# A change to a kernel

A Trainium2 kernel in raw Bass. Each change is traced through the code before it is run; then its result is given, and at the end why.

## The inputs

From the reference program:

~~~python
kernel_name = 'mk_prb_d1_jaxref_r8_0e0523'
~~~

The reference program's inputs, by name, type and shape:

~~~text
L0_attn_x: float32 [32, 256, 128]
L0_attn_Wq: float32 [128, 128]
L0_attn_bq: float32 [128]
L0_attn_Wk: float32 [128, 128]
L0_attn_bk: float32 [128]
L0_attn_Wv: float32 [128, 128]
L0_attn_bv: float32 [128]
L0_attn_Wl: float32 [128, 128]
L0_attn_bl: float32 [128]
L0_attn_Wo: float32 [128, 128]
L0_attn_bo: float32 [128]
L0_ffn_gate_w: float32 [128, 8]
L0_ffn_gate_b: float32 [8]
L0_ffn_w1: float32 [8, 128, 512]
L0_ffn_b1: float32 [8, 512]
L0_ffn_w2: float32 [8, 512, 128]
L0_ffn_b2: float32 [8, 128]
L0_ffn_ln_g: float32 [128]
L0_ffn_ln_b: float32 [128]
~~~

## The kernel

This version passes the check below. Parts that the changes do not touch are left out, as marked.

~~~python
from contextlib import ExitStack
import numpy as np
import concourse.bass as bass
from concourse import mybir
from concourse.alu_op_type import AluOpType as ALU
F32 = mybir.dt.float32
F32R = mybir.dt.float32r
ACT = mybir.ActivationFunctionType
AX = mybir.AxisListType
P = 128
D = 128
SEQ = 256
BLK = 512
T = BLK // P
H = 16
HD = D // H
PL = H // 4
E = 8
FF = 512
FC = FF // P
NCH = E * FC
EPS = 1e-5
TEMP = 0.9
SCALE = 1.0 / float(np.sqrt(HD))
RING = 10
HRING = 4
LAG = 8
PSLOTS = 2
UNITS = H
MAX0 = 11
NORM_AT = 4
WO_AT = 8
MT_AT = 28
DOWN_AT = (-1, -1, -1, 1, 3, 5, 7, 9)
GT_AT = 1
ACCT_AT = 11
def build(nc, x, wq, bq, wk, bk, wv, bv, wl, wlp, bl, blp, wo, bo, gate_w, gate_b, w1, b1t, w2, b2t,
          ln_g, ln_b, out):
    NB = x.shape[0] * x.shape[1] // BLK
    x_blk = x.rearrange("(b s) (p u) d -> b p s (u d)", s=2, u=2)
    out_blk = out.rearrange("(b s) (p u) d -> b p s (u d)", s=2, u=2)
    with ExitStack() as ctx:
        def sb(name, shape, dt=F32):
            return ctx.enter_context(nc.sbuf_tensor(name, shape, dt))
        def ps(name, shape):
            return ctx.enter_context(nc.psum_tensor(name, shape, F32))
        def sem(name):
            return ctx.enter_context(nc.semaphore(name))
        q_dram = nc.dram_tensor("q_dram", [4, 24, PL, BLK], F32).ap()
        k_dram = nc.dram_tensor("k_dram", [4, 24, PL, BLK], F32).ap()
        m_dram = nc.dram_tensor("m_dram", [4, PL, BLK], F32).ap()
        g_dram = nc.dram_tensor("g_dram", [E, BLK], F32).ap()
        o_dram = nc.dram_tensor("o_dram", [4, 16, PL, BLK], F32).ap()
        w1_hi, w1_lo = sb("w1_hi", [P, NCH, P], F32R), sb("w1_lo", [P, NCH, P], F32R)
        w2_hi, w2_lo = sb("w2_hi", [P, NCH, P], F32R), sb("w2_lo", [P, NCH, P], F32R)
        wq_hi, wq_lo = sb("wq_hi", [P, D], F32R), sb("wq_lo", [P, D], F32R)
        wk_hi, wk_lo = sb("wk_hi", [P, D], F32R), sb("wk_lo", [P, D], F32R)
# ... lines 58 to 60 left out
        cols = sb("cols", [P, 4])
# ... lines 62 to 67 left out
        lng_bc = sb("lng_bc", [P, D])
        ident = sb("ident", [P, P])
        gw_raw = sb("gw_raw", [P, E])
        before = sb("before", [P, E, E])
# ... lines 72 to 75 left out
        xn = sb("xn", [P, T, D])
        xT_next = sb("xT_next", [P, 2, BLK], F32R)
        xT = sb("xT", [P, 2, BLK], F32R)
        qf, kf = sb("qf", [P, BLK]), sb("kf", [P, BLK])
        Qs, Ks = sb("Qs", [P, PL, BLK], F32R), sb("Ks", [P, PL, BLK], F32R)
        V1 = sb("V1", [P, T, H, 2 * HD])
        mx = sb("mx", [P, T, H])
        mT = sb("mT", [H, BLK], F32R)
        prob = sb("prob", [P, PSLOTS, 2, BLK])
        o_sb = sb("o_sb", [P, PL, BLK])
        q_hl, k_hl = prob[:, 0].bitcast(F32R), prob[:, 1].bitcast(F32R)
        num, den = sb("num", [P, BLK]), sb("den", [P, BLK])
        xres, base = sb("xres", [P, T, D]), sb("base", [P, T, D])
        z, gexp, gate = sb("z", [P, T, E]), sb("gexp", [P, T, E]), sb("gate", [P, T, E])
# ... lines 90 to 92 left out
        G = sb("G", [P, E, BLK])
        h = sb("h", [P, HRING, BLK])
        h_hi, h_lo = sb("h_hi", [P, RING, BLK], F32R), sb("h_lo", [P, RING, BLK], F32R)
        y_g, accT = sb("y_g", [P, BLK]), sb("accT", [P, BLK])
        stats2, mv2, vare2, rstd2 = sb("stats2", [P, T, 6]), sb("mv2", [P, T, 2]), sb("vare2", [P, T]), sb("rstd2", [P, T])
        fin = sb("fin", [P, T, D])
        up_ps = ps("up_ps", [P, 2, BLK])
        y_ps = ps("y_ps", [P, 2, BLK])
        s_ps = ps("s_ps", [P, 2, 2, BLK])
        a_ps, b_ps = s_ps[:, 1, 0, :], s_ps[:, 1, 1, :]
        accT_ps, xT_ps = y_ps[:, 0, :], y_ps[:, 1, :]
        w_in = sem("w_in")
        stage_in = [sem("stage_in0"), sem("stage_in1")]
        stage_used = sem("stage_used")
# ... lines 107 to 116 left out
        xT_ps_ready = sem("xT_ps_ready")
        xT_step = sem("xT_step")
        qkvg_ps = sem("qkvg_ps")
        qk_out = sem("qk_out")
        qk_split = sem("qk_split")
        v_ready = sem("v_ready")
        z_step = sem("z_step")
        keep_step = sem("keep_step")
        qk_stored = sem("qk_stored")
        qk_loaded = sem("qk_loaded")
        scores_ready = sem("scores_ready")
        max_done = sem("max_done")
        mT_ps_ready = sem("mT_ps_ready")
        mT_ready = sem("mT_ready")
        m_stored = sem("m_stored")
        m_loaded = sem("m_loaded")
        exp_done = sem("exp_done")
        av_done = sem("av_done")
        o_out = sem("o_out")
        o_stored = sem("o_stored")
# ... lines 137 to 139 left out
        base_ready = sem("base_ready")
# ... lines 141 to 149 left out
        lo_done = sem("lo_done")
# ... lines 151 to 153 left out
        ln2_step = sem("ln2_step")
        rstd2_ready = sem("rstd2_ready")
        fin_step = sem("fin_step")
        out_done = sem("out_done")
        W_SMALL = 16 * 18
        LN1, LN2, ZST, KEEP, GST, NORM = 3, 4, 3, 6, 4, 2
        ACC = 2 * E
        def unit(n):
            return n // 4, n % 2 * 2, n // 2 % 2
        def has_max_unit(n):
            return MAX0 <= n < MAX0 + UNITS
# ... lines 165 to 169 left out
        def _(sp):
# ... lines 171 to 177 left out
            sp.dma_start(x_sb[:, :, :].rearrange("p (s u) d -> p s (u d)", s=2), x_blk[0]).then_inc(x_in, 16)
            for n in range(2):
                sp.dma_start(G[:, 4 * n:4 * n + 4, :], halves[n]).then_inc(stage_in[n], 16)
            def block_moves(b, first, x_next):
                s = (lambda v: v) if isinstance(b, int) else sp.snap
                w_split, w_qks, w_max = s(b * 4 + 4), s(b * 96 + 96), s(b + 1)
                w_16, w_prev_max = s(b * 16 + 16), s(b * 2 * UNITS)
                w_olast, w_o4 = s(b * 4 + 4), s(b * 64 + 64)
                w_acc, w_up, w_xt = s(b * ACC), s(b * NCH), s(b * 2 + 2)
                sp.wait_ge(qk_split, w_split)
                for dram, src in ((q_dram, (0, 0, 1)), (k_dram, (0, 1, 0))):
                    t = q_hl if dram is q_dram else k_hl
                    for c in range(3):
                        sp.dma_start(dram[:, 8 * c:8 * c + 8, :, :].rearrange("j r g n -> (r g) j n"),
                                     t[:, src[c], :].bitcast(F32)).then_inc(qk_stored, 16)
                sp.wait_ge(qk_stored, w_qks)
                if not first:
                    sp.wait_ge(scores_ready, w_prev_max)
                for j in range(4):
                    sp.dma_start(Qs[32 * j:32 * j + 24, :, :].bitcast(F32), q_dram[j]).then_inc(qk_loaded, 16)
                    sp.dma_start(Ks[32 * j:32 * j + 24, :, :].bitcast(F32), k_dram[j]).then_inc(qk_loaded, 16)
                sp.wait_ge(mT_ready, w_max)
                sp.dma_start(m_dram.rearrange("j g n -> (j g) n"), mT[:, :].bitcast(F32)).then_inc(m_stored, 16)
                sp.wait_ge(m_stored, w_16)
# ... lines 202 to 213 left out
                if not first:
                    sp.wait_ge(acc_step, w_acc)
                sp.dma_start(G[:, :, :], g_dram.partition_broadcast(P)).then_inc(g_loaded, 16)
                sp.wait_ge(o_out, w_olast)
                for j in range(4):
                    sp.dma_start(o_dram[j], o_sb[32 * j:32 * j + 16, :, :]).then_inc(o_stored, 16)
                sp.wait_ge(o_stored, w_o4)
                sp.dma_start(num[:, :], o_dram[:, 0:8, :, :].rearrange("j r g n -> (r g) j n")).then_inc(o_loaded, 16)
                sp.dma_start(den[:, :], o_dram[:, 8:16, :, :].rearrange("j r g n -> (r g) j n")).then_inc(o_loaded, 16)
            block_moves(0, True, x_blk[1])
            with sp.Fori(0, NB - 2) as i:
                block_moves(i + 1, False, x_blk[2:NB][i])
            block_moves(NB - 1, False, x_blk[NB - 1])
        @block.gpsimd
        def _(pool):
            nc.gpsimd.memset(ident[:, :], 0.0)
# ... lines 230 to 237 left out
            def rstd_of(b):
                pool.wait_ge(ln1_step, b * LN1 + 3)
                nc.gpsimd.tensor_tensor(rstd[:, :], vare[:, :], half[:, :], ALU.pow).then_inc(rstd_ready, 1)
# ... lines 241 to 252 left out
            def rstd2_of(b):
                pool.wait_ge(ln2_step, b * LN2 + 3)
                nc.gpsimd.tensor_tensor(rstd2[:, :], vare2[:, :], half[:, :], ALU.pow).then_inc(rstd2_ready, 1)
            pool.sem_inc(out_done, 16)
            pool.wait_ge(small_ready, 1)
            rstd_of(0)
            residual(0, True)
# ... lines 260 to 264 left out
                        residual(i + 1, False)
                rstd_of(i + 2)
                rstd2_of(i)
            for n in range(NCH):
                low_part(NB - 1, n)
            rstd2_of(NB - 1)
        @block.scalar
        def _(act):
            act.wait_ge(small_ready, 1)
            def take_qk(b):
                act.wait_ge(qkvg_ps, b * 4 + 1)
                nc.scalar.activation(qf[:, :], a_ps[:, :], ACT.Identity, bias=cols[:, 0:1]).then_inc(qk_out, 1)
                act.wait_ge(qkvg_ps, b * 4 + 2)
                nc.scalar.activation(kf[:, :], b_ps[:, :], ACT.Identity, bias=cols[:, 3:4]).then_inc(qk_out, 1)
            def gate_exp(b):
                act.wait_ge(z_step, b * ZST + 2)
                nc.scalar.activation(gexp[:, :, :], z[:, :, :], ACT.Exp, scale=1.0 / TEMP).then_inc(gexp_ready, 1)
            def softmax_exp(b, n):
                act.wait_ge(scores_ready, b * 2 * UNITS + UNITS + n + 1)
                if n >= PSLOTS:
                    act.wait_ge(av_done, b * UNITS + n - PSLOTS + 1)
                nc.scalar.activation(prob[:, n % PSLOTS], s_ps[:, n % 2], ACT.Exp, scale=SCALE).then_inc(exp_done, 1)
            def gelu(b, n):
                act.wait_ge(up_done, b * NCH + n + 1)
                if n >= HRING:
                    act.wait_ge(lo_done, b * NCH + n - HRING + 1)
                nc.scalar.activation(h[:, n % HRING, :], up_ps[:, n % 2, :], ACT.Gelu, bias=b1_sb[:, n:n + 1]).then_inc(gelu_done, 1)
                if n >= RING:
                    act.wait_ge(down_done, b * NCH + n - RING + 1)
                nc.scalar.activation(h_hi[:, n % RING, :], up_ps[:, n % 2, :], ACT.Gelu, bias=b1_sb[:, n:n + 1]).then_inc(gelu_done, 1)
            def softmax_phase(b):
                gate_exp(b)
                for n in range(UNITS):
                    softmax_exp(b, n)
            def store_out(b):
                act.wait_ge(fin_step, b * 2 + 2)
                act.dma_start(out_blk[b], fin[:, :, :].rearrange("p (s u) d -> p s (u d)", s=2)).then_inc(out_done, 16)
            take_qk(0)
            for n in range(2):
                act.wait_ge(stage_used, n + 1)
                act.dma_start(G[:, 4 * n:4 * n + 4, :].rearrange("p a (b c) -> p (a b) c", c=P),
                              halves[2 + n]).then_inc(stage_in[n], 16)
            softmax_phase(0)
            with act.Fori(0, NB - 1) as i:
                for n in range(NCH):
                    gelu(i, n)
                    if n == 1:
                        take_qk(i + 1)
                softmax_phase(i + 1)
                store_out(i)
            for n in range(NCH):
                gelu(NB - 1, n)
            store_out(NB - 1)
            act.wait_ge(out_done, 16 * NB + 16)
        @block.vector
        def _(dve):
            def setup():
                count = [0]
                def step(ins):
                    count[0] += 1
                    ins.then_inc(dve_const, 1)
                def stepped():
                    dve.wait_ge(dve_const, count[0])
                nc.vector.memset(Ks[:, :, :].bitcast(F32), -1.0)
                nc.vector.memset(up_ps[:, :, :], 0.0)
                step(nc.vector.memset(V1[:, :, :, HD:2 * HD], 1.0))
                dve.wait_ge(w_in, W_SMALL)
# ... lines 332 to 371 left out
            def ln1_stats(b):
                dve.wait_ge(x_in, b * 16 + 16)
                norm_stats(b, lambda t: x_sb[:, t, :], stats, mv, vare, ln1_step, LN1)
            def ln1_apply(b):
                dve.wait_ge(rstd_ready, b + 1)
                for t in range(T):
                    last = nc.vector.tensor_scalar(xn[:, t, :], x_sb[:, t, :], mv[:, t, 0:1], rstd[:, t:t + 1],
                                                   ALU.subtract, ALU.mult)
                last.then_inc(xn_ready, 1)
            def take_xT(b, first):
                dve.wait_ge(xT_ps_ready, b + 1)
                if not first:
                    dve.wait_ge(xT_moved, b * 16)
                nc.vector.tensor_copy(xT_next[:, 0, :], xT_ps).then_inc(xT_step, 1)
                dve.wait_ge(xT_step, b * 2 + 1)
                nc.vector.tensor_tensor(xT_next[:, 1, :], xT_ps, xT_next[:, 0, :].bitcast(F32),
                                        ALU.subtract).then_inc(xT_step, 1)
            def split_qk(b):
                for m, (f, hl) in enumerate(((qf, q_hl), (kf, k_hl))):
                    dve.wait_ge(qk_out, b * 2 + m + 1)
                    nc.vector.tensor_copy(hl[:, 0, :], f[:, :]).then_inc(qk_split, 1)
                    dve.wait_ge(qk_split, b * 4 + 2 * m + 1)
                    nc.vector.tensor_tensor(hl[:, 1, :], f[:, :], hl[:, 0, :].bitcast(F32), ALU.subtract).then_inc(qk_split, 1)
            def take_v(b, first):
                dve.wait_ge(qkvg_ps, b * 4 + 3)
                nc.vector.tensor_tensor(V1[:, :, :, 0:HD], a_ps[:, :].rearrange("p (t h d) -> p t h d", t=T, h=H),
                                        v_bias[:, :].rearrange("p (h d) -> p h d", h=H).unsqueeze(1).broadcast_to((P, T, H, HD)),
                                        ALU.add).then_inc(v_ready, 1)
            def take_logits(b):
# ... lines 401 to 429 left out
            def take_mT(b, first):
                dve.wait_ge(mT_ps_ready, b + 1)
                if not first:
                    dve.wait_ge(m_stored, b * 16)
                nc.vector.tensor_copy(mT[:, :], a_ps[0:H, :]).then_inc(mT_ready, 1)
            def gates(b):
                dve.wait_ge(gexp_ready, b + 1)
                nc.vector.tensor_tensor(gexp[:, :, :], gexp[:, :, :], keep[:, :, :], ALU.mult).then_inc(gate_step, 1)
                dve.wait_ge(gate_step, b * GST + 1)
                nc.vector.tensor_reduce(gsum[:, :], gexp[:, :, :], axis=AX.X, op=ALU.add).then_inc(gate_step, 1)
                dve.wait_ge(gate_step, b * GST + 2)
                nc.vector.reciprocal(gsum[:, :], gsum[:, :]).then_inc(gate_step, 1)
                dve.wait_ge(gate_step, b * GST + 3)
                nc.vector.tensor_tensor(gate[:, :, :], gexp[:, :, :], gsum[:, :].unsqueeze(2).broadcast_to((P, T, E)),
                                        ALU.mult).then_inc(gate_step, 1)
            def take_gT(b, first):
                dve.wait_ge(gT_ps_ready, b + 1)
                if not first:
                    dve.wait_ge(g_stored, b * 16)
                nc.vector.tensor_copy(gT[:, :], up_ps[0:E, 1, :]).then_inc(gT_ready, 1)
            def take_o(b, g, first):
                dve.wait_ge(av_done, b * UNITS + 4 * g + 4)
                if g == 0 and not first:
                    dve.wait_ge(o_stored, b * 64)
                nc.vector.tensor_copy(o_sb[:, g, :], up_ps[:, g % 2, :]).then_inc(o_out, 1)
            def attn_norm(b):
                dve.wait_ge(o_loaded, b * 32 + 32)
                nc.vector.reciprocal(den[:, :], den[:, :]).then_inc(norm_step, 1)
                dve.wait_ge(norm_step, b * NORM + 1)
                nc.vector.tensor_tensor(num[:, :], num[:, :], den[:, :], ALU.mult).then_inc(norm_step, 1)
            def attn_add(b):
                dve.wait_ge(wo_ps_ready, b + 1)
                dve.wait_ge(xres_ready, b + 1)
                nc.vector.tensor_tensor(base[:, :, :], b_ps[:, :].rearrange("p (t d) -> p t d", t=T), xres[:, :, :],
                                        ALU.add).then_inc(base_ready, 1)
            def gate_y(b, e):
                if e == 0:
                    dve.wait_ge(g_loaded, b * 16 + 16)
                dve.wait_ge(down_done, b * NCH + FC * (e + 1))
                if e >= 2:
                    dve.wait_ge(acc_step, b * ACC + 2 * e - 1)
                dst = accT[:, :] if e == 0 else y_g[:, :]
                nc.vector.scalar_tensor_tensor(dst, y_ps[:, e % 2, :], b2_sb[:, e:e + 1], G[:, e, :], ALU.add, ALU.mult).then_inc(acc_step, 1)
            def add_y(b, e):
                if e == 0:
                    return
                dve.wait_ge(acc_step, b * ACC + 2 * e)
                nc.vector.tensor_tensor(accT[:, :], accT[:, :], y_g[:, :], ALU.add).then_inc(acc_step, 2 if e == E - 1 else 1)
            def ln2(b):
                dve.wait_ge(accT_ps_ready, b + 1)
                norm_stats(b, lambda t: accT_ps[:, t * D:(t + 1) * D], stats2, mv2, vare2, ln2_step, LN2)
                dve.wait_ge(rstd2_ready, b + 1)
                dve.wait_ge(out_done, b * 16 + 16)
                for t in range(T):
                    last = nc.vector.tensor_scalar(fin[:, t, :], accT_ps[:, t * D:(t + 1) * D], mv2[:, t, 0:1],
                                                   rstd2[:, t:t + 1], ALU.subtract, ALU.mult)
                last.then_inc(ln2_step, 1)
                dve.wait_ge(ln2_step, b * LN2 + 4)
                nc.vector.tensor_tensor(fin[:, :, :], fin[:, :, :], lng_bc[:, :].unsqueeze(1).broadcast_to((P, T, D)),
                                        ALU.mult).then_inc(fin_step, 1)
                dve.wait_ge(fin_step, b * 2 + 1)
                nc.vector.tensor_tensor(fin[:, :, :], fin[:, :, :], base[:, :, :], ALU.add).then_inc(fin_step, 1)
            setup()
            ln1_stats(0)
            ln1_apply(0)
# ... lines 495 to 504 left out
            take_gT(0, True)
            ln1_stats(1)
            ln1_apply(1)
            for g in range(PL):
                take_o(0, g, True)
            take_xT(1, False)
            with dve.Fori(0, NB - 1) as i:
                for n in range(NCH):
                    if n == 2:
                        split_qk(i + 1)
                    if n == 3:
                        take_v(i + 1, False)
                        take_logits(i + 1)
                    if n == NORM_AT:
# ... lines 519 to 529 left out
                gate_y(i, E - 3)
                add_y(i, E - 3)
                gates(i + 1)
                take_gT(i + 1, False)
                gate_y(i, E - 2)
                add_y(i, E - 2)
                take_o(i + 1, 0, False)
                ln1_stats(i + 2)
                ln1_apply(i + 2)
                take_o(i + 1, 1, False)
                gate_y(i, E - 1)
                add_y(i, E - 1)
                take_o(i + 1, 2, False)
                ln2(i)
                take_o(i + 1, 3, False)
                take_xT(i + 2, False)
            last_b = NB - 1
            attn_norm(last_b)
            attn_add(last_b)
            for e in range(E):
                gate_y(last_b, e)
                add_y(last_b, e)
            ln2(last_b)
        @block.tensor
        def _(pe):
            def split_product(dst, w_hi, w_lo, m_hi, m_lo, first=True, last=True):
                nc.tensor.matmul(dst, w_hi, m_hi, start=first, stop=False)
                nc.tensor.matmul(dst, w_lo, m_hi, start=False, stop=False)
                return nc.tensor.matmul(dst, w_hi, m_lo, start=False, stop=last)
# ... lines 559 to 566 left out
                nc.tensor.matmul(b_ps[:, 2 * D:3 * D], base[:, 0, :], xn[:, 3, :], start=True, stop=True)
                nc.tensor.matmul(b_ps[:, 3 * D:3 * D + 1], xres[:, 0, :], cols[:, 1:2], start=True, stop=True).then_inc(setup_pe, 1)
                pe.wait_ge(small_ready, 1)
            def make_xT(b, y_ps_used=None):
                if y_ps_used is not None:
                    pe.wait_ge(*y_ps_used)
                pe.wait_ge(xn_ready, b + 1)
                for t in range(T):
                    last = nc.tensor.transpose(xT_ps[:, t * P:(t + 1) * P], xn[:, t, :], ident[:, :])
                last.then_inc(xT_ps_ready, 1)
            def make_qk(b):
                pe.wait_ge(xT_step, b * 2 + 2)
                split_product(a_ps[:, :], wq_hi[:, :], wq_lo[:, :], xT_next[:, 0, :], xT_next[:, 1, :]).then_inc(qkvg_ps, 1)
                split_product(b_ps[:, :], wk_hi[:, :], wk_lo[:, :], xT_next[:, 0, :], xT_next[:, 1, :]).then_inc(qkvg_ps, 1)
            def make_v_logits(b):
                pe.wait_ge(qk_out, b * 2 + 1)
                for t in range(T):
                    tok = slice(t * P, (t + 1) * P)
                    last = split_product(a_ps[:, tok], xT_next[:, 0, tok], xT_next[:, 1, tok], wv_hi[:, :], wv_lo[:, :])
                last.then_inc(qkvg_ps, 1)
                pe.wait_ge(qk_out, b * 2 + 2)
                for t in range(T):
                    tok = slice(t * P, (t + 1) * P)
                    last = split_product(b_ps[:, t * E:(t + 1) * E], xT_next[:, 0, tok], xT_next[:, 1, tok], gw_hi[:, :], gw_lo[:, :])
                last.then_inc(qkvg_ps, 1)
            def max_scores(b, n, first):
                g, j, s = unit(n)
                if n == 0:
                    pe.wait_ge(qk_loaded, b * 128 + 128)
                if n == 1:
                    pe.wait_ge(v_ready, b + 1)
                    pe.wait_ge(*((z_step, 1) if first else (base_ready, b)))
                if n >= 2:
                    pe.wait_ge(max_done, b * UNITS + n - 1)
                for u in range(2):
# ... lines 602 to 607 left out
            def make_mT(b):
                pe.wait_ge(max_done, b * UNITS + UNITS)
                for t in range(T):
                    last = nc.tensor.transpose(a_ps[0:H, t * P:(t + 1) * P], mx[:, t, :], ident[:, :])
                last.then_inc(mT_ps_ready, 1)
            def soft_scores(b, n):
                g, j, s = unit(n)
# ... lines 615 to 643 left out
            def attn_out(b, b_ps_used):
                pe.wait_ge(norm_step, b * NORM + 2)
                pe.wait_ge(*b_ps_used)
                for t in range(T):
                    last = nc.tensor.matmul(b_ps[:, t * D:(t + 1) * D], num[:, t * P:(t + 1) * P], wo_sb[:, :],
                                            start=True, stop=True)
                last.then_inc(wo_ps_ready, 1)
            def up(b, n):
                if n == 0:
                    pe.wait_ge(xT_moved, b * 16 + 16)
                if n < 2:
                    pe.wait_ge(o_out, b * PL + PL - 1 + n)
                else:
                    pe.wait_ge(gelu_done, b * 2 * NCH + 2 * n - 2)
                split_product(up_ps[:, n % 2, :], w1_hi[:, n, :], w1_lo[:, n, :], xT[:, 0, :], xT[:, 1, :]).then_inc(up_done, 1)
            def down(b, n):
                e, c = n // FC, n % FC
                pe.wait_ge(lo_done, b * NCH + n + 1)
                if c == 0 and e >= 2:
                    pe.wait_ge(acc_step, b * ACC + max(1, 2 * (e - 2)))
                split_product(y_ps[:, e % 2, :], w2_hi[:, n, :], w2_lo[:, n, :], h_hi[:, n % RING, :], h_lo[:, n % RING, :],
                              first=c == 0, last=c == FC - 1).then_inc(down_done, 1)
            def make_accT(b):
                pe.wait_ge(acc_step, b * ACC + ACC)
                for t in range(T):
                    last = nc.tensor.transpose(accT_ps[:, t * D:(t + 1) * D], accT[:, t * P:(t + 1) * P], ident[:, :])
                last.then_inc(accT_ps_ready, 1)
            def softmax_phase(b, former=None):
                def deferred(n):
                    for m, at in enumerate(DOWN_AT):
                        if at == n and former is not None:
                            down(former, NCH - LAG + m)
# ... lines 676 to 684 left out
                    deferred(n)
                    if former is not None and n == ACCT_AT:
                        make_accT(former)
                make_xT(b + 1, None if former is None else (ln2_step, former * LN2 + LN2))
            setup()
            make_xT(0)
            make_qk(0)
            make_v_logits(0)
            for n in range(UNITS):
                max_scores(0, n, True)
            make_mT(0)
            softmax_phase(0)
            pe.wait_ge(stage_used, 4)
            with pe.Fori(0, NB - 1) as i:
                for n in range(NCH):
                    up(i, n)
                    if n == 1:
                        make_qk(i + 1)
                    if n == 3:
                        make_v_logits(i + 1)
                    if n == WO_AT:
                        attn_out(i, (z_step, i * ZST + ZST + 1))
                    if has_max_unit(n):
                        max_scores(i + 1, n - MAX0, False)
                    if n >= LAG:
                        down(i, n - LAG)
                    if n == MT_AT:
                        make_mT(i + 1)
                softmax_phase(i + 1, i)
            attn_out(NB - 1, (exp_done, NB * UNITS))
            for n in range(NCH):
                up(NB - 1, n)
                if n >= LAG:
                    down(NB - 1, n - LAG)
            for n in range(NCH - LAG, NCH):
                down(NB - 1, n)
            make_accT(NB - 1)
def kernel(**inputs):
# ... lines 723 to 742 left out
    for name, v in laid.items():
        v = np.ascontiguousarray(v)
        arrays["in_" + name] = v
        args.append(nc.dram_tensor("in_" + name, v.shape, _mybir.dt.from_np(v.dtype), kind="ExternalInput").ap())
    out = nc.dram_tensor("out", a["L0_attn_x"].shape, _mybir.dt.float32, kind="ExternalOutput").ap()
# ... lines 748 to 751 left out
~~~

## The check

Each version is built for the chip and then run in the instruction-level simulator with its race detector on. The run must end, and the outputs must be finite and agree with the reference within bounds. A version can fail by a data race, a semaphore race, a deadlock, NaN or inf, wrong values, a read of memory that it has not written, or a refusal by the build. The simulator fills memory that was never written with NaN and refuses most reads of bytes that still belong to an earlier tile.

## Change 1, to the kernel above

~~~diff
--- before.py
+++ after.py
@@ -27,13 +27,17 @@
 LAG = 8
 PSLOTS = 2
 UNITS = H
-MAX0 = 11
+MAX0 = 8
 NORM_AT = 4
 WO_AT = 8
 MT_AT = 28
-DOWN_AT = (-1, -1, -1, 1, 3, 5, 7, 9)
+STAGE = 6
+DOWN_AT = (-1, -1, -1, 0, 1, 2, 3, 4)
 GT_AT = 1
-ACCT_AT = 11
+ACCT_AT = 6
+XT_AT = 8
+QK_AT = 11
+UP0_AT = 13
 def build(nc, x, wq, bq, wk, bk, wv, bv, wl, wlp, bl, blp, wo, bo, gate_w, gate_b, w1, b1t, w2, b2t,
           ln_g, ln_b, out):
     NB = x.shape[0] * x.shape[1] // BLK
@@ -46,11 +50,11 @@
             return ctx.enter_context(nc.psum_tensor(name, shape, F32))
         def sem(name):
             return ctx.enter_context(nc.semaphore(name))
-        q_dram = nc.dram_tensor("q_dram", [4, 24, PL, BLK], F32).ap()
-        k_dram = nc.dram_tensor("k_dram", [4, 24, PL, BLK], F32).ap()
+        q_dram = nc.dram_tensor("q_dram", [4, 32, PL, BLK], F32).ap()
+        k_dram = nc.dram_tensor("k_dram", [4, 32, PL, BLK], F32).ap()
         m_dram = nc.dram_tensor("m_dram", [4, PL, BLK], F32).ap()
         g_dram = nc.dram_tensor("g_dram", [E, BLK], F32).ap()
-        o_dram = nc.dram_tensor("o_dram", [4, 16, PL, BLK], F32).ap()
+        o_dram = nc.dram_tensor("o_dram", [4, 32, PL, BLK], F32).ap()
         w1_hi, w1_lo = sb("w1_hi", [P, NCH, P], F32R), sb("w1_lo", [P, NCH, P], F32R)
         w2_hi, w2_lo = sb("w2_hi", [P, NCH, P], F32R), sb("w2_lo", [P, NCH, P], F32R)
         wq_hi, wq_lo = sb("wq_hi", [P, D], F32R), sb("wq_lo", [P, D], F32R)
@@ -76,14 +80,12 @@
         xn = sb("xn", [P, T, D])
         xT_next = sb("xT_next", [P, 2, BLK], F32R)
         xT = sb("xT", [P, 2, BLK], F32R)
-        qf, kf = sb("qf", [P, BLK]), sb("kf", [P, BLK])
         Qs, Ks = sb("Qs", [P, PL, BLK], F32R), sb("Ks", [P, PL, BLK], F32R)
         V1 = sb("V1", [P, T, H, 2 * HD])
         mx = sb("mx", [P, T, H])
         mT = sb("mT", [H, BLK], F32R)
         prob = sb("prob", [P, PSLOTS, 2, BLK])
         o_sb = sb("o_sb", [P, PL, BLK])
-        q_hl, k_hl = prob[:, 0].bitcast(F32R), prob[:, 1].bitcast(F32R)
         num, den = sb("num", [P, BLK]), sb("den", [P, BLK])
         xres, base = sb("xres", [P, T, D]), sb("base", [P, T, D])
         z, gexp, gate = sb("z", [P, T, E]), sb("gexp", [P, T, E]), sb("gate", [P, T, E])
@@ -93,14 +95,15 @@
         G = sb("G", [P, E, BLK])
         h = sb("h", [P, HRING, BLK])
         h_hi, h_lo = sb("h_hi", [P, RING, BLK], F32R), sb("h_lo", [P, RING, BLK], F32R)
+        q_hl, k_hl = h_hi[:, STAGE:STAGE + 2, :], h_hi[:, STAGE + 2:STAGE + 4, :]
         y_g, accT = sb("y_g", [P, BLK]), sb("accT", [P, BLK])
         stats2, mv2, vare2, rstd2 = sb("stats2", [P, T, 6]), sb("mv2", [P, T, 2]), sb("vare2", [P, T]), sb("rstd2", [P, T])
         fin = sb("fin", [P, T, D])
         up_ps = ps("up_ps", [P, 2, BLK])
         y_ps = ps("y_ps", [P, 2, BLK])
         s_ps = ps("s_ps", [P, 2, 2, BLK])
-        a_ps, b_ps = s_ps[:, 1, 0, :], s_ps[:, 1, 1, :]
-        accT_ps, xT_ps = y_ps[:, 0, :], y_ps[:, 1, :]
+        a_ps, b_ps = y_ps[:, 0, :], y_ps[:, 1, :]
+        mT_ps = s_ps[0:H, 0, 0, :]
         w_in = sem("w_in")
         stage_in = [sem("stage_in0"), sem("stage_in1")]
         stage_used = sem("stage_used")
@@ -117,7 +120,8 @@
         xT_ps_ready = sem("xT_ps_ready")
         xT_step = sem("xT_step")
         qkvg_ps = sem("qkvg_ps")
-        qk_out = sem("qk_out")
+        strips_set = sem("strips_set")
+        strips_stored = sem("strips_stored")
         qk_split = sem("qk_split")
         v_ready = sem("v_ready")
         z_step = sem("z_step")
@@ -178,24 +182,20 @@
             sp.dma_start(x_sb[:, :, :].rearrange("p (s u) d -> p s (u d)", s=2), x_blk[0]).then_inc(x_in, 16)
             for n in range(2):
                 sp.dma_start(G[:, 4 * n:4 * n + 4, :], halves[n]).then_inc(stage_in[n], 16)
-            def block_moves(b, first, x_next):
-                s = (lambda v: v) if isinstance(b, int) else sp.snap
-                w_split, w_qks, w_max = s(b * 4 + 4), s(b * 96 + 96), s(b + 1)
-                w_16, w_prev_max = s(b * 16 + 16), s(b * 2 * UNITS)
-                w_olast, w_o4 = s(b * 4 + 4), s(b * 64 + 64)
-                w_acc, w_up, w_xt = s(b * ACC), s(b * NCH), s(b * 2 + 2)
-                sp.wait_ge(qk_split, w_split)
-                for dram, src in ((q_dram, (0, 0, 1)), (k_dram, (0, 1, 0))):
-                    t = q_hl if dram is q_dram else k_hl
+            def store_qk():
+                for dram, t, src in ((q_dram, q_hl, (0, 0, 1)), (k_dram, k_hl, (0, 1, 0))):
                     for c in range(3):
                         sp.dma_start(dram[:, 8 * c:8 * c + 8, :, :].rearrange("j r g n -> (r g) j n"),
                                      t[:, src[c], :].bitcast(F32)).then_inc(qk_stored, 16)
-                sp.wait_ge(qk_stored, w_qks)
-                if not first:
-                    sp.wait_ge(scores_ready, w_prev_max)
-                for j in range(4):
-                    sp.dma_start(Qs[32 * j:32 * j + 24, :, :].bitcast(F32), q_dram[j]).then_inc(qk_loaded, 16)
-                    sp.dma_start(Ks[32 * j:32 * j + 24, :, :].bitcast(F32), k_dram[j]).then_inc(qk_loaded, 16)
+            def load_qk():
+                sp.dma_start(Qs[:, :, :].bitcast(F32), q_dram.rearrange("j r g n -> (j r) g n")).then_inc(qk_loaded, 16)
+                sp.dma_start(Ks[:, :, :].bitcast(F32), k_dram.rearrange("j r g n -> (j r) g n")).then_inc(qk_loaded, 16)
+            def block_moves(b, x_next, first=False, last=False):
+                s = (lambda v: v) if isinstance(b, int) else sp.snap
+                w_split, w_qks, w_max = s(b * 4 + 8), s(b * 96 + 192), s(b + 1)
+                w_16, w_scores = s(b * 16 + 16), s(b * 2 * UNITS + 2 * UNITS)
+                w_olast = s(b * 4 + 4)
+                w_acc, w_up, w_xt = s(b * ACC), s(b * NCH), s(b * 2 + 2)
                 sp.wait_ge(mT_ready, w_max)
                 sp.dma_start(m_dram.rearrange("j g n -> (j g) n"), mT[:, :].bitcast(F32)).then_inc(m_stored, 16)
                 sp.wait_ge(m_stored, w_16)
@@ -214,16 +214,30 @@
                 if not first:
                     sp.wait_ge(acc_step, w_acc)
                 sp.dma_start(G[:, :, :], g_dram.partition_broadcast(P)).then_inc(g_loaded, 16)
+                if not last:
+                    sp.wait_ge(qk_split, w_split)
+                    store_qk()
                 sp.wait_ge(o_out, w_olast)
-                for j in range(4):
-                    sp.dma_start(o_dram[j], o_sb[32 * j:32 * j + 16, :, :]).then_inc(o_stored, 16)
-                sp.wait_ge(o_stored, w_o4)
+                sp.dma_start(o_dram.rearrange("j r g n -> (j r) g n"), o_sb[:, :, :]).then_inc(o_stored, 16)
+                if not last:
+                    sp.wait_ge(qk_stored, w_qks)
+                    sp.wait_ge(scores_ready, w_scores)
+                    load_qk()
+                sp.wait_ge(o_stored, w_16)
                 sp.dma_start(num[:, :], o_dram[:, 0:8, :, :].rearrange("j r g n -> (r g) j n")).then_inc(o_loaded, 16)
                 sp.dma_start(den[:, :], o_dram[:, 8:16, :, :].rearrange("j r g n -> (r g) j n")).then_inc(o_loaded, 16)
-            block_moves(0, True, x_blk[1])
+            sp.wait_ge(strips_set, 1)
+            sp.dma_start(q_dram.rearrange("j r g n -> (j r) g n"), Ks[:, :, :].bitcast(F32)).then_inc(strips_stored, 16)
+            sp.dma_start(k_dram.rearrange("j r g n -> (j r) g n"), Ks[:, :, :].bitcast(F32)).then_inc(strips_stored, 16)
+            sp.wait_ge(strips_stored, 32)
+            sp.wait_ge(qk_split, 4)
+            store_qk()
+            sp.wait_ge(qk_stored, 96)
+            load_qk()
+            block_moves(0, x_blk[1], first=True)
             with sp.Fori(0, NB - 2) as i:
-                block_moves(i + 1, False, x_blk[2:NB][i])
-            block_moves(NB - 1, False, x_blk[NB - 1])
+                block_moves(i + 1, x_blk[2:NB][i])
+            block_moves(NB - 1, x_blk[NB - 1], last=True)
         @block.gpsimd
         def _(pool):
             nc.gpsimd.memset(ident[:, :], 0.0)
@@ -253,6 +267,12 @@
             def rstd2_of(b):
                 pool.wait_ge(ln2_step, b * LN2 + 3)
                 nc.gpsimd.tensor_tensor(rstd2[:, :], vare2[:, :], half[:, :], ALU.pow).then_inc(rstd2_ready, 1)
+            def result(b):
+                pool.wait_ge(ln2_step, b * LN2 + 4)
+                nc.gpsimd.tensor_tensor(fin[:, :, :], fin[:, :, :], lng_bc[:, :].unsqueeze(1).broadcast_to((P, T, D)),
+                                        ALU.mult).then_inc(fin_step, 1)
+                pool.wait_ge(fin_step, b * 2 + 1)
+                nc.gpsimd.tensor_tensor(fin[:, :, :], fin[:, :, :], base[:, :, :], ALU.add).then_inc(fin_step, 1)
             pool.sem_inc(out_done, 16)
             pool.wait_ge(small_ready, 1)
             rstd_of(0)
@@ -265,17 +285,14 @@
                         residual(i + 1, False)
                 rstd_of(i + 2)
                 rstd2_of(i)
+                result(i)
             for n in range(NCH):
                 low_part(NB - 1, n)
             rstd2_of(NB - 1)
+            result(NB - 1)
         @block.scalar
         def _(act):
             act.wait_ge(small_ready, 1)
-            def take_qk(b):
-                act.wait_ge(qkvg_ps, b * 4 + 1)
-                nc.scalar.activation(qf[:, :], a_ps[:, :], ACT.Identity, bias=cols[:, 0:1]).then_inc(qk_out, 1)
-                act.wait_ge(qkvg_ps, b * 4 + 2)
-                nc.scalar.activation(kf[:, :], b_ps[:, :], ACT.Identity, bias=cols[:, 3:4]).then_inc(qk_out, 1)
             def gate_exp(b):
                 act.wait_ge(z_step, b * ZST + 2)
                 nc.scalar.activation(gexp[:, :, :], z[:, :, :], ACT.Exp, scale=1.0 / TEMP).then_inc(gexp_ready, 1)
@@ -284,11 +301,13 @@
                 if n >= PSLOTS:
                     act.wait_ge(av_done, b * UNITS + n - PSLOTS + 1)
                 nc.scalar.activation(prob[:, n % PSLOTS], s_ps[:, n % 2], ACT.Exp, scale=SCALE).then_inc(exp_done, 1)
-            def gelu(b, n):
+            def gelu(b, n, stage_free):
                 act.wait_ge(up_done, b * NCH + n + 1)
                 if n >= HRING:
                     act.wait_ge(lo_done, b * NCH + n - HRING + 1)
                 nc.scalar.activation(h[:, n % HRING, :], up_ps[:, n % 2, :], ACT.Gelu, bias=b1_sb[:, n:n + 1]).then_inc(gelu_done, 1)
+                if n == STAGE:
+                    act.wait_ge(*stage_free)
                 if n >= RING:
                     act.wait_ge(down_done, b * NCH + n - RING + 1)
                 nc.scalar.activation(h_hi[:, n % RING, :], up_ps[:, n % 2, :], ACT.Gelu, bias=b1_sb[:, n:n + 1]).then_inc(gelu_done, 1)
@@ -299,7 +318,6 @@
             def store_out(b):
                 act.wait_ge(fin_step, b * 2 + 2)
                 act.dma_start(out_blk[b], fin[:, :, :].rearrange("p (s u) d -> p s (u d)", s=2)).then_inc(out_done, 16)
-            take_qk(0)
             for n in range(2):
                 act.wait_ge(stage_used, n + 1)
                 act.dma_start(G[:, 4 * n:4 * n + 4, :].rearrange("p a (b c) -> p (a b) c", c=P),
@@ -307,13 +325,11 @@
             softmax_phase(0)
             with act.Fori(0, NB - 1) as i:
                 for n in range(NCH):
-                    gelu(i, n)
-                    if n == 1:
-                        take_qk(i + 1)
+                    gelu(i, n, (qk_stored, i * 96 + 192))
                 softmax_phase(i + 1)
                 store_out(i)
             for n in range(NCH):
-                gelu(NB - 1, n)
+                gelu(NB - 1, n, (qk_split, NB * 4 + 4))
             store_out(NB - 1)
             act.wait_ge(out_done, 16 * NB + 16)
         @block.vector
@@ -325,7 +341,7 @@
                     ins.then_inc(dve_const, 1)
                 def stepped():
                     dve.wait_ge(dve_const, count[0])
-                nc.vector.memset(Ks[:, :, :].bitcast(F32), -1.0)
+                nc.vector.memset(Ks[:, :, :].bitcast(F32), -1.0).then_inc(strips_set, 1)
                 nc.vector.memset(up_ps[:, :, :], 0.0)
                 step(nc.vector.memset(V1[:, :, :, HD:2 * HD], 1.0))
                 dve.wait_ge(w_in, W_SMALL)
@@ -382,19 +398,20 @@
                 dve.wait_ge(xT_ps_ready, b + 1)
                 if not first:
                     dve.wait_ge(xT_moved, b * 16)
-                nc.vector.tensor_copy(xT_next[:, 0, :], xT_ps).then_inc(xT_step, 1)
+                nc.vector.tensor_copy(xT_next[:, 0, :], b_ps).then_inc(xT_step, 1)
                 dve.wait_ge(xT_step, b * 2 + 1)
-                nc.vector.tensor_tensor(xT_next[:, 1, :], xT_ps, xT_next[:, 0, :].bitcast(F32),
+                nc.vector.tensor_tensor(xT_next[:, 1, :], b_ps, xT_next[:, 0, :].bitcast(F32),
                                         ALU.subtract).then_inc(xT_step, 1)
             def split_qk(b):
-                for m, (f, hl) in enumerate(((qf, q_hl), (kf, k_hl))):
-                    dve.wait_ge(qk_out, b * 2 + m + 1)
-                    nc.vector.tensor_copy(hl[:, 0, :], f[:, :]).then_inc(qk_split, 1)
+                for m, (ps_, bias, hl) in enumerate(((a_ps, cols[:, 0:1], q_hl), (b_ps, cols[:, 3:4], k_hl))):
+                    dve.wait_ge(qkvg_ps, b * 4 + m + 1)
+                    nc.vector.tensor_scalar(hl[:, 0, :], ps_, bias, None, ALU.add).then_inc(qk_split, 1)
                     dve.wait_ge(qk_split, b * 4 + 2 * m + 1)
-                    nc.vector.tensor_tensor(hl[:, 1, :], f[:, :], hl[:, 0, :].bitcast(F32), ALU.subtract).then_inc(qk_split, 1)
+                    nc.vector.scalar_tensor_tensor(hl[:, 1, :], ps_, bias, hl[:, 0, :].bitcast(F32), ALU.add,
+                                                   ALU.subtract).then_inc(qk_split, 1)
             def take_v(b, first):
                 dve.wait_ge(qkvg_ps, b * 4 + 3)
-                nc.vector.tensor_tensor(V1[:, :, :, 0:HD], a_ps[:, :].rearrange("p (t h d) -> p t h d", t=T, h=H),
+                nc.vector.tensor_tensor(V1[:, :, :, 0:HD], a_ps.rearrange("p (t h d) -> p t h d", t=T, h=H),
                                         v_bias[:, :].rearrange("p (h d) -> p h d", h=H).unsqueeze(1).broadcast_to((P, T, H, HD)),
                                         ALU.add).then_inc(v_ready, 1)
             def take_logits(b):
@@ -431,7 +448,7 @@
                 dve.wait_ge(mT_ps_ready, b + 1)
                 if not first:
                     dve.wait_ge(m_stored, b * 16)
-                nc.vector.tensor_copy(mT[:, :], a_ps[0:H, :]).then_inc(mT_ready, 1)
+                nc.vector.tensor_copy(mT[:, :], mT_ps).then_inc(mT_ready, 1)
             def gates(b):
                 dve.wait_ge(gexp_ready, b + 1)
                 nc.vector.tensor_tensor(gexp[:, :, :], gexp[:, :, :], keep[:, :, :], ALU.mult).then_inc(gate_step, 1)
@@ -460,7 +477,8 @@
             def attn_add(b):
                 dve.wait_ge(wo_ps_ready, b + 1)
                 dve.wait_ge(xres_ready, b + 1)
-                nc.vector.tensor_tensor(base[:, :, :], b_ps[:, :].rearrange("p (t d) -> p t d", t=T), xres[:, :, :],
+                dve.wait_ge(lo_done, b * NCH + 1)
+                nc.vector.tensor_tensor(base[:, :, :], b_ps.rearrange("p (t d) -> p t d", t=T), xres[:, :, :],
                                         ALU.add).then_inc(base_ready, 1)
             def gate_y(b, e):
                 if e == 0:
@@ -475,20 +493,16 @@
                     return
                 dve.wait_ge(acc_step, b * ACC + 2 * e)
                 nc.vector.tensor_tensor(accT[:, :], accT[:, :], y_g[:, :], ALU.add).then_inc(acc_step, 2 if e == E - 1 else 1)
-            def ln2(b):
+            def ln2_stats(b):
                 dve.wait_ge(accT_ps_ready, b + 1)
-                norm_stats(b, lambda t: accT_ps[:, t * D:(t + 1) * D], stats2, mv2, vare2, ln2_step, LN2)
+                norm_stats(b, lambda t: a_ps[:, t * D:(t + 1) * D], stats2, mv2, vare2, ln2_step, LN2)
+            def ln2_apply(b):
                 dve.wait_ge(rstd2_ready, b + 1)
                 dve.wait_ge(out_done, b * 16 + 16)
                 for t in range(T):
-                    last = nc.vector.tensor_scalar(fin[:, t, :], accT_ps[:, t * D:(t + 1) * D], mv2[:, t, 0:1],
+                    last = nc.vector.tensor_scalar(fin[:, t, :], a_ps[:, t * D:(t + 1) * D], mv2[:, t, 0:1],
                                                    rstd2[:, t:t + 1], ALU.subtract, ALU.mult)
                 last.then_inc(ln2_step, 1)
-                dve.wait_ge(ln2_step, b * LN2 + 4)
-                nc.vector.tensor_tensor(fin[:, :, :], fin[:, :, :], lng_bc[:, :].unsqueeze(1).broadcast_to((P, T, D)),
-                                        ALU.mult).then_inc(fin_step, 1)
-                dve.wait_ge(fin_step, b * 2 + 1)
-                nc.vector.tensor_tensor(fin[:, :, :], fin[:, :, :], base[:, :, :], ALU.add).then_inc(fin_step, 1)
             setup()
             ln1_stats(0)
             ln1_apply(0)
@@ -505,14 +519,15 @@
             take_gT(0, True)
             ln1_stats(1)
             ln1_apply(1)
-            for g in range(PL):
-                take_o(0, g, True)
+            take_o(0, 0, True)
+            take_o(0, 1, True)
             take_xT(1, False)
+            take_o(0, 2, True)
+            split_qk(1)
+            take_o(0, 3, True)
             with dve.Fori(0, NB - 1) as i:
                 for n in range(NCH):
-                    if n == 2:
-                        split_qk(i + 1)
-                    if n == 3:
+                    if n == 1:
                         take_v(i + 1, False)
                         take_logits(i + 1)
                     if n == NORM_AT:
@@ -530,26 +545,29 @@
                 gate_y(i, E - 3)
                 add_y(i, E - 3)
                 gates(i + 1)
-                take_gT(i + 1, False)
                 gate_y(i, E - 2)
                 add_y(i, E - 2)
+                take_gT(i + 1, False)
+                ln1_stats(i + 2)
                 take_o(i + 1, 0, False)
-                ln1_stats(i + 2)
-                ln1_apply(i + 2)
-                take_o(i + 1, 1, False)
                 gate_y(i, E - 1)
                 add_y(i, E - 1)
+                ln1_apply(i + 2)
+                ln2_stats(i)
+                take_o(i + 1, 1, False)
+                ln2_apply(i)
+                take_xT(i + 2, False)
                 take_o(i + 1, 2, False)
-                ln2(i)
+                split_qk(i + 2)
                 take_o(i + 1, 3, False)
-                take_xT(i + 2, False)
             last_b = NB - 1
             attn_norm(last_b)
             attn_add(last_b)
             for e in range(E):
                 gate_y(last_b, e)
                 add_y(last_b, e)
-            ln2(last_b)
+            ln2_stats(last_b)
+            ln2_apply(last_b)
         @block.tensor
         def _(pe):
             def split_product(dst, w_hi, w_lo, m_hi, m_lo, first=True, last=True):
@@ -567,35 +585,34 @@
                 nc.tensor.matmul(b_ps[:, 2 * D:3 * D], base[:, 0, :], xn[:, 3, :], start=True, stop=True)
                 nc.tensor.matmul(b_ps[:, 3 * D:3 * D + 1], xres[:, 0, :], cols[:, 1:2], start=True, stop=True).then_inc(setup_pe, 1)
                 pe.wait_ge(small_ready, 1)
-            def make_xT(b, y_ps_used=None):
-                if y_ps_used is not None:
-                    pe.wait_ge(*y_ps_used)
+            def make_xT(b, b_ps_used=None):
+                if b_ps_used is not None:
+                    pe.wait_ge(*b_ps_used)
                 pe.wait_ge(xn_ready, b + 1)
                 for t in range(T):
-                    last = nc.tensor.transpose(xT_ps[:, t * P:(t + 1) * P], xn[:, t, :], ident[:, :])
+                    last = nc.tensor.transpose(b_ps[:, t * P:(t + 1) * P], xn[:, t, :], ident[:, :])
                 last.then_inc(xT_ps_ready, 1)
-            def make_qk(b):
+            def make_qk(b, a_ps_used=None):
                 pe.wait_ge(xT_step, b * 2 + 2)
-                split_product(a_ps[:, :], wq_hi[:, :], wq_lo[:, :], xT_next[:, 0, :], xT_next[:, 1, :]).then_inc(qkvg_ps, 1)
-                split_product(b_ps[:, :], wk_hi[:, :], wk_lo[:, :], xT_next[:, 0, :], xT_next[:, 1, :]).then_inc(qkvg_ps, 1)
+                if a_ps_used is not None:
+                    pe.wait_ge(*a_ps_used)
+                split_product(a_ps, wq_hi[:, :], wq_lo[:, :], xT_next[:, 0, :], xT_next[:, 1, :]).then_inc(qkvg_ps, 1)
+                split_product(b_ps, wk_hi[:, :], wk_lo[:, :], xT_next[:, 0, :], xT_next[:, 1, :]).then_inc(qkvg_ps, 1)
             def make_v_logits(b):
-                pe.wait_ge(qk_out, b * 2 + 1)
+                pe.wait_ge(qk_split, b * 4 + 2)
                 for t in range(T):
                     tok = slice(t * P, (t + 1) * P)
                     last = split_product(a_ps[:, tok], xT_next[:, 0, tok], xT_next[:, 1, tok], wv_hi[:, :], wv_lo[:, :])
                 last.then_inc(qkvg_ps, 1)
-                pe.wait_ge(qk_out, b * 2 + 2)
+                pe.wait_ge(qk_split, b * 4 + 4)
                 for t in range(T):
                     tok = slice(t * P, (t + 1) * P)
                     last = split_product(b_ps[:, t * E:(t + 1) * E], xT_next[:, 0, tok], xT_next[:, 1, tok], gw_hi[:, :], gw_lo[:, :])
                 last.then_inc(qkvg_ps, 1)
-            def max_scores(b, n, first):
+            def max_scores(b, n):
                 g, j, s = unit(n)
                 if n == 0:
-                    pe.wait_ge(qk_loaded, b * 128 + 128)
-                if n == 1:
-                    pe.wait_ge(v_ready, b + 1)
-                    pe.wait_ge(*((z_step, 1) if first else (base_ready, b)))
+                    pe.wait_ge(qk_loaded, b * 32 + 32)
                 if n >= 2:
                     pe.wait_ge(max_done, b * UNITS + n - 1)
                 for u in range(2):
@@ -608,7 +625,7 @@
             def make_mT(b):
                 pe.wait_ge(max_done, b * UNITS + UNITS)
                 for t in range(T):
-                    last = nc.tensor.transpose(a_ps[0:H, t * P:(t + 1) * P], mx[:, t, :], ident[:, :])
+                    last = nc.tensor.transpose(mT_ps[:, t * P:(t + 1) * P], mx[:, t, :], ident[:, :])
                 last.then_inc(mT_ps_ready, 1)
             def soft_scores(b, n):
                 g, j, s = unit(n)
@@ -656,9 +673,13 @@
                 else:
                     pe.wait_ge(gelu_done, b * 2 * NCH + 2 * n - 2)
                 split_product(up_ps[:, n % 2, :], w1_hi[:, n, :], w1_lo[:, n, :], xT[:, 0, :], xT[:, 1, :]).then_inc(up_done, 1)
-            def down(b, n):
+            def down(b, n, a_ps_used=None):
                 e, c = n // FC, n % FC
                 pe.wait_ge(lo_done, b * NCH + n + 1)
+                if n == 0:
+                    pe.wait_ge(*a_ps_used)
+                if c == 0 and e == 1:
+                    pe.wait_ge(base_ready, b + 1)
                 if c == 0 and e >= 2:
                     pe.wait_ge(acc_step, b * ACC + max(1, 2 * (e - 2)))
                 split_product(y_ps[:, e % 2, :], w2_hi[:, n, :], w2_lo[:, n, :], h_hi[:, n % RING, :], h_lo[:, n % RING, :],
@@ -666,7 +687,7 @@
             def make_accT(b):
                 pe.wait_ge(acc_step, b * ACC + ACC)
                 for t in range(T):
-                    last = nc.tensor.transpose(accT_ps[:, t * D:(t + 1) * D], accT[:, t * P:(t + 1) * P], ident[:, :])
+                    last = nc.tensor.transpose(a_ps[:, t * D:(t + 1) * D], accT[:, t * P:(t + 1) * P], ident[:, :])
                 last.then_inc(accT_ps_ready, 1)
             def softmax_phase(b, former=None):
                 def deferred(n):
@@ -685,37 +706,44 @@
                     deferred(n)
                     if former is not None and n == ACCT_AT:
                         make_accT(former)
-                make_xT(b + 1, None if former is None else (ln2_step, former * LN2 + LN2))
+                    if n == XT_AT:
+                        make_xT(b + 1, (z_step, 1) if former is None else None)
+                    if n == QK_AT:
+                        make_qk(b + 1, (v_ready, 1) if former is None else (ln2_step, former * LN2 + LN2))
+                    if n == UP0_AT:
+                        if former is None:
+                            pe.wait_ge(stage_used, 4)
+                        up(b, 0)
             setup()
             make_xT(0)
             make_qk(0)
             make_v_logits(0)
             for n in range(UNITS):
-                max_scores(0, n, True)
+                max_scores(0, n)
             make_mT(0)
             softmax_phase(0)
-            pe.wait_ge(stage_used, 4)
             with pe.Fori(0, NB - 1) as i:
                 for n in range(NCH):
-                    up(i, n)
+                    if n > 0:
+                        up(i, n)
                     if n == 1:
-                        make_qk(i + 1)
-                    if n == 3:
                         make_v_logits(i + 1)
+                    if has_max_unit(n):
+                        max_scores(i + 1, n - MAX0)
+                    if n >= LAG:
+                        down(i, n - LAG, (v_ready, i + 2))
                     if n == WO_AT:
                         attn_out(i, (z_step, i * ZST + ZST + 1))
-                    if has_max_unit(n):
-                        max_scores(i + 1, n - MAX0, False)
-                    if n >= LAG:
-                        down(i, n - LAG)
                     if n == MT_AT:
                         make_mT(i + 1)
                 softmax_phase(i + 1, i)
-            attn_out(NB - 1, (exp_done, NB * UNITS))
             for n in range(NCH):
-                up(NB - 1, n)
+                if n > 0:
+                    up(NB - 1, n)
+                if n == WO_AT:
+                    attn_out(NB - 1, (qk_split, NB * 4 + 4))
                 if n >= LAG:
-                    down(NB - 1, n - LAG)
+                    down(NB - 1, n - LAG, (qk_split, NB * 4 + 2))
             for n in range(NCH - LAG, NCH):
                 down(NB - 1, n)
             make_accT(NB - 1)
~~~

### Trace

1. The hunks in order.
 - Constants: MAX0 8, DOWN_AT packed, ACCT_AT 6; new STAGE, XT_AT, QK_AT, UP0_AT.
 - `q_dram`, `k_dram`, `o_dram` grow to 32 rows per strip.
 - `qf`, `kf` go; `q_hl`, `k_hl` move from `prob` to `h_hi` slots 6-9.
 - `a_ps`, `b_ps` move to the `y_ps` banks; `mT_ps` is in `s_ps` bank 0.
 - `qk_out` goes; `strips_set` and `strips_stored` come.
 - SP: `store_qk`, `load_qk`, a prologue, one DMA per whole transfer, new counts for `qk_loaded` and `o_stored`.
 - Pool: `result(b)` takes the last two `fin` operations.
 - ACT: `take_qk` goes; `gelu` gains `stage_free`.
 - DVE: `split_qk` reads PSUM with a bias; `ln2` is split in two; order changes.
 - PE: `make_qk` and `up(b, 0)` move into `softmax_phase`, and `make_xT` moves from its end to position XT_AT; `max_scores`, `down`, `attn_out` change waits.

2. Do the strips hold written data before `load_qk`? The DVE memset of `Ks` increments `strips_set`. SP waits 1, copies all 128 rows to both DRAM tensors, and waits `strips_stored` 32, which is two DMAs of 16. `store_qk` overwrites rows 0-23, then `qk_stored` 96 is six DMAs of 16. The load brings 32 rows per strip, with -1.0 in rows 24-31. Every loaded byte was written, and the `strips_stored` wait orders both the DRAM overwrite and the reload of `Ks`.

3. Do the `qk_loaded` counts agree? `load_qk` has two DMAs, so 32 per block; PE waits `b * 32 + 32`. Block 0 needs 32, block 1 needs 64. Block 1 is loaded inside `block_moves(0)` after `w_scores` = 32, which is 16 maximum units plus 16 softmax units of block 0. The counts match, and the Qs and Ks readers of block 0 are finished at that wait.

4. Does staging in `h_hi` slots 6-9 collide with the FFN? Chunks 26-29 of the former block hold those slots at its end. Their downs are deferred at positions -1, 0, 1 and 2, ahead of `make_qk` at 11 on PE. The Trainium skill (TensorE page) says matmuls start and complete in program order, so `qkvg_ps` seen by `split_qk` comes after those reads. In the other direction `gelu(i, 6)` waits `qk_stored` at `i * 96 + 192`: for i = 0 that is 192, blocks 0 and 1 both stored. In the last block it waits `qk_split` at `NB * 4 + 4`, the split of the surplus block NB. Those waits close the slots.

5. Do `a_ps` and `b_ps` collide with the downs? In a loop trip, `make_accT(former)` waits all 16 `acc_step` counts, so both `y_ps` banks have been read. `make_xT` follows it on PE. `make_qk` waits `xT_step` for `b_ps` and `ln2_step, former * 4 + 4` for `a_ps`. `norm_stats` supplies three of those counts by the wait on `b * LN2 + 3`, and `ln2_apply` the fourth. `down(i, 0)` waits `v_ready` i + 2 and e = 1 waits `base_ready` i + 1. Each reuse has a printed wait.

6. Are the new operands legal? `scalar_tensor_tensor(hl[:, 1, :], ps_, bias, hl[:, 0, :]...)` has one PSUM tensor and one SBUF tensor; the PSUM page's limit is one PSUM tensor input, and the pointer scalar does not count. Pool's `result` touches `fin`, `lng_bc` and `base`, all SBUF. Nothing here is refused on the printed operands.

7. Does `up(b, 0)` at position 13 find its bank? It waits `o_out` at `b * PL + 3`, three copies, so `take_o(b, 2)` is done. DVE issues that after `take_xT(b + 1)`, whose transposes come at position 8. For block 0 this closes if `weigh` of unit 11 is issued by position 13; the body of `softmax_phase` is left out, so its lag is not judged.

8. The output move remains. The new SP line is `sp.dma_start(o_dram.rearrange("j r g n -> (j r) g n"), o_sb[:, :, :]).then_inc(o_stored, 16)`. It replaces four DMAs of 16. SP's own wait becomes `sp.wait_ge(o_stored, w_16)`, that is b * 16 + 16, where the former `w_o4` was b * 64 + 64. So `o_stored` is 16 after block 0 and 32 after block 1.
 The other waiter is `take_o`: `if g == 0 and not first: dve.wait_ge(o_stored, b * 64)`. Does a hunk change it? The hunk at old 431 ends within the start of `gates`, and the next starts at old 460 inside `attn_add`; both carry the same offset of 17. `take_o` lies between them and stands as it was.

9. Follow the numbers. In the prologue `take_o(0, 0, True)` skips the wait, and block 0 raises `o_stored` to 16. In the first loop trip, i = 0, DVE reaches `take_o(1, 0, False)` and waits for 64.
 Could more increments arrive? The next is in `block_moves(1)`, behind `sp.wait_ge(o_out, w_olast)` with w_olast = 1 * 4 + 4 = 8. `o_out` stands at 4, and only `take_o(1, 0..3)` raises it. Even with that store the value would be 32. SP waits on DVE and DVE on SP.
 Is there an unseen increment? The former total of 64 per block was exactly the four printed DMAs, and the new SP wait of 16 per block is exactly the one printed DMA, so the counts leave no room for one.

10. Does the trip occur at all? `x_blk[1]` is used, so NB is at least 2, and `dve.Fori(0, NB - 1)` runs at least once. DVE stops before `gate_y(0, 7)`, so `acc_step` of block 0 never reaches 16. PE then blocks in `make_accT(0)` at position 6, and SP blocks on `acc_step` 16 in `block_moves(1)` even before its `o_out` wait. ACT and Pool starve after them.

11. The remaining places, briefly. `mT_ps` in `s_ps` bank 0 is written after all 16 `max_done`; its reader is `take_mT`, and the first softmax score that overwrites it has waits in left-out lines. `attn_add` gains a `lo_done` wait of one chunk, which Pool meets from `gelu` 0. `store_out` still waits `fin_step` b * 2 + 2, which Pool's two increments provide. None of these shows a fault.

12. Weighing: the unmatched `o_stored` wait in `take_o` is certain on every schedule, in the first loop trip, with no earlier fault found in the printed lines. The forecast is a hang: DVE waits for 64 on a semaphore that stays at 16, and the simulator finds no engine able to go on.

Verdict before the run: it deadlocks (chance of passing: 2 in 100).

### Result

The version deadlocked.

~~~text
DeadlockException: Deadlock detected!
simulate(): machine quiescent with 42 timeline(s) still parked — deadlock:
  core 0 I-150: parked on SemWait { wait: SyncWait { sync_type: semaphore, id: 150, ant_name: Some("acc_step"), wait_mode: sem_ge_reg, wait_value: None, wait_reg: Some("SP_tmp_127") }, receive_overhead_ns: 0 }
  core 0 I-1535: parked on SemWait { wait: SyncWait { sync_type: semaphore, id: 134, ant_name: Some("o_stored"), wait_mode: sem_ge_reg, wait_value: None, wait_reg: Some("DVE_tmp_1532") }, receive_overhead_ns: 7 }
  core 0 I-2670: parked on SemWait { wait: SyncWait { sync_type: semaphore, id: 150, ant_name: Some("acc_step"), wait_mode: sem_ge_reg, wait_value: None, wait_reg: Some("PE_tmp_2667") }, receive_overhead_ns: 29 }
~~~

## Trying a fix

Steps 8 to 10 found this fault: I-1535 is DVE parked on `o_stored` in `take_o(1, 0, False)`, which asks `b * 64`; I-150 (SP) and I-2670 (PE) wait on `acc_step` behind it. The wait must count 16 per block, as SP's `w_16` does.

~~~diff
--- before.py
+++ after.py
@@ -468,5 +468,5 @@
                 dve.wait_ge(av_done, b * UNITS + 4 * g + 4)
                 if g == 0 and not first:
-                    dve.wait_ge(o_stored, b * 64)
+                    dve.wait_ge(o_stored, b * 16)
                 nc.vector.tensor_copy(o_sb[:, g, :], up_ps[:, g % 2, :]).then_inc(o_out, 1)
             def attn_norm(b):
~~~

One store per block raises `o_stored` by 16, so `b * 16` is reached exactly when every earlier block's output store has landed, and `o_sb` may be overwritten. No other printed waiter uses the old total. The risk is a second fault behind the hang: a race or cycle in the moved PE work, the `h_hi` staging or the left-out parts of `softmax_phase`, which the first run stopped too early to show. Chance of passing: 77 in 100.

The patched version passed the check.

The run confirms that the hang is gone and that no second fault shows in the simulator; the patched version was not run on a chip. The patch cures the fault: `b * 16` is the count that the earlier blocks' single stores reach. It gives up nothing of the change. The change's other hunks ran only together, so none is proven alone, and no other printed wait needs mending.

## Why change 1 failed

A wait must ask for a count that can be reached by increments that do not themselves depend on that wait. The Trainium skill (DMA page) has a DMA's completion raise its semaphore by 16 once all its data has landed, so a chip would hang too; not run. Before the change, four stores per block gave 64, and `b * 64` held `take_o` until all of them had finished reading `o_sb`. After the change one store per block gives 16, and the next store comes only after the `take_o` that waits for 64.

The trace in hindsight. The trace's forecast was right, and steps 8 to 10 decided it; the message and the passing run bear them out.

Step 7 left the lag of `weigh` open, and step 11 left the waits of the first softmax score in left-out lines. The patched version contains both places unchanged, so its pass shows that neither fails in the simulator; it settles nothing about a chip. That PE reached position 6 rested on left-out lines of `softmax_phase`; its parked `acc_step` wait fits that.

To carry over. When several DMAs that increment one semaphore are merged into one, recount every wait on that semaphore on every engine, including those in functions the diff does not show as changed. A first-block exemption can delay the bad wait until the second block.
